# A change to a kernel

A Trainium2 kernel in Tile. Each change is traced through the code before it is run; then its result is given, and at the end why.

## The reference

~~~python
import numpy as np
import jax
import jax.numpy as jnp
def _softmax(x, axis=-1):
    return jax.nn.softmax(x, axis=axis)
def _gelu(x):
    return jax.nn.gelu(x, approximate=True)
def _silu(x):
    return jax.nn.silu(x)
def _sigmoid(x):
    return jax.nn.sigmoid(x)
def _layernorm(x, axis=-1, eps=1e-05):
    m = jnp.mean(x, axis=axis, keepdims=True)
    v = jnp.var(x, axis=axis, keepdims=True)
    return (x - m) / jnp.sqrt(v + eps)
def _scatter_add(tgt, idx, src, axis=0):
    return tgt.at[idx].add(src)
def _segment_sum(src, seg, n):
    return jax.ops.segment_sum(src, seg, n)
kernel_name = 'mk_xattn_ffn_d1_seqx_r4_dacac5'
def setup_inputs(seed: int=0):
    np.random.seed(seed)
    _w = jnp.asarray
    def _rec_inputs():
        import jax
        import jax.numpy as jnp
        _rk = jax.random.key(seed)
        x = 7.22e-05 + 1 * jax.random.normal(jax.random.fold_in(_rk, 1), (16, 128, 512), jnp.float32)
        _lenS = 128 - jax.random.randint(jax.random.fold_in(_rk, 7), (16,), 0, max(1, 128 // 4) + 1, jnp.int32)
        _lenS2 = 128 - jax.random.randint(jax.random.fold_in(_rk, 8), (16,), 0, max(1, 128 // 4) + 1, jnp.int32)
        _ctx_512P = jax.random.normal(jax.random.fold_in(_rk, 11), (16, 16, 128), jnp.float32)
        _ctx_512c = jax.random.dirichlet(jax.random.fold_in(_rk, 511), 0.3 * jnp.ones((16,), jnp.float32), (16, 128))
        _ctx_512t = jnp.einsum('bsk,bkd->bsd', _ctx_512c, _ctx_512P)
        _ctx_512t = _ctx_512t * jax.lax.rsqrt(jnp.mean(jnp.square(_ctx_512t)) + 1e-12) * 0.953939
        ctx_512 = -0.000514642 + 1.00011 * (_ctx_512t + 0.3 * jax.random.normal(jax.random.fold_in(_rk, 611), (16, 128, 128), jnp.float32))
        return (x, ctx_512)
    x, ctx_512 = _rec_inputs()
    def _L0_xattn_setup():
        import jax, jax.numpy as jnp
        import numpy as np
        import math
        NUM_Q_HEADS = 32
        NUM_KV_HEADS = 8
        key = jax.random.key(seed)
        k1, k2, k3 = jax.random.split(key, 3)
        B, S, E = (2, 512, 512)
        kv_E = NUM_KV_HEADS * (E // NUM_Q_HEADS)
        q = jax.random.normal(k1, (B, S, E), dtype=jnp.float32)
        k = jax.random.normal(k2, (B, S, kv_E), dtype=jnp.float32)
        v = jax.random.normal(k3, (B, S, kv_E), dtype=jnp.float32)
        return {'q': q, 'k': k, 'v': v}
    _L0_xattn_all = _L0_xattn_setup()
    _L0_xattn_in = {k: v for k, v in _L0_xattn_all.items() if k in ()}
    del _L0_xattn_all
    def _L0_ffn_setup():
        import jax, jax.numpy as jnp
        import numpy as np
        from jax import lax
        TOP_K = 8
        N_GROUP = 8
        TOPK_GROUP = 4
        SCALING = 2.5
        def _gate(x_flat, gate_weight, e_bias):
            T = x_flat.shape[0]
            E = gate_weight.shape[0]
            logits = x_flat @ gate_weight.T
            scores = jax.nn.sigmoid(logits)
            sfc = scores + e_bias
            grp = sfc.reshape(T, N_GROUP, E // N_GROUP)
            group_scores = lax.top_k(grp, 2)[0].sum(-1)
            _, gidx = lax.top_k(group_scores, TOPK_GROUP)
            rows = jnp.arange(T)[:, None]
            group_mask = jnp.zeros((T, N_GROUP), sfc.dtype).at[rows, gidx].set(1.0)
            score_mask = jnp.repeat(group_mask, E // N_GROUP, axis=1)
            masked = jnp.where(score_mask > 0, sfc, 0.0)
            _, tidx = lax.top_k(masked, TOP_K)
            tw = jnp.take_along_axis(scores, tidx, axis=1)
            tw = tw / (tw.sum(-1, keepdims=True) + 1e-20)
            tw = tw * SCALING
            return (tidx, tw)
        key = jax.random.key(seed)
        ks = jax.random.split(key, 9)
        B, S, D, I, E = (1, 256, 512, 256, 32)
        s = 0.02
        return {'hidden_states': jax.random.normal(ks[0], (B, S, D), jnp.float32), 'gate_weight': jax.random.normal(ks[1], (E, D), jnp.float32) * s, 'e_bias': jnp.zeros((E,), jnp.float32), 'w1': jax.random.normal(ks[2], (E, I, D), jnp.float32) * s, 'w2': jax.random.normal(ks[3], (E, D, I), jnp.float32) * s, 'w3': jax.random.normal(ks[4], (E, I, D), jnp.float32) * s, 'shared_w1': jax.random.normal(ks[5], (I, D), jnp.float32) * s, 'shared_w2': jax.random.normal(ks[6], (D, I), jnp.float32) * s, 'shared_w3': jax.random.normal(ks[7], (I, D), jnp.float32) * s}
    _L0_ffn_all = _L0_ffn_setup()
    _L0_ffn_in = {k: v for k, v in _L0_ffn_all.items() if k in ('gate_weight', 'e_bias', 'w1', 'w2', 'w3', 'shared_w1', 'shared_w2', 'shared_w3')}
    del _L0_ffn_all
    return {'x': x, 'ctx_512': ctx_512, 'L0_ffn_gate_weight': _L0_ffn_in['gate_weight'], 'L0_ffn_e_bias': _L0_ffn_in['e_bias'], 'L0_ffn_w1': _L0_ffn_in['w1'], 'L0_ffn_w2': _L0_ffn_in['w2'], 'L0_ffn_w3': _L0_ffn_in['w3'], 'L0_ffn_shared_w1': _L0_ffn_in['shared_w1'], 'L0_ffn_shared_w2': _L0_ffn_in['shared_w2'], 'L0_ffn_shared_w3': _L0_ffn_in['shared_w3']}
def reference(x, ctx_512, L0_ffn_gate_weight, L0_ffn_e_bias, L0_ffn_w1, L0_ffn_w2, L0_ffn_w3, L0_ffn_shared_w1, L0_ffn_shared_w2, L0_ffn_shared_w3):
    import jax
    import jax.numpy as jnp
    def _L0_xattn_ref(q, k, v):
        import jax, jax.numpy as jnp
        import numpy as np
        import math
        NUM_Q_HEADS = 32
        NUM_KV_HEADS = 8
        B, S, E = q.shape
        H, KV = (NUM_Q_HEADS, NUM_KV_HEADS)
        D = E // H
        G = H // KV
        scale = math.sqrt(D)
        qh = q.reshape(B, S, KV, G, D).transpose(0, 2, 3, 1, 4)
        kh = k.reshape(B, S, KV, D).transpose(0, 2, 1, 3)
        vh = v.reshape(B, S, KV, D).transpose(0, 2, 1, 3)
        scores = jnp.einsum('bkgsd,bktd->bkgst', qh, kh) / scale
        weights = jax.nn.softmax(scores, axis=-1)
        out = jnp.einsum('bkgst,bktd->bkgsd', weights, vh)
        return out.transpose(0, 3, 1, 2, 4).reshape(B, S, E)
    def _L0_ffn_ref(hidden_states, gate_weight, e_bias, w1, w2, w3, shared_w1, shared_w2, shared_w3):
        import jax, jax.numpy as jnp
        import numpy as np
        from jax import lax
        TOP_K = 8
        N_GROUP = 8
        TOPK_GROUP = 4
        SCALING = 2.5
        def _gate(x_flat, gate_weight, e_bias):
            T = x_flat.shape[0]
            E = gate_weight.shape[0]
            logits = x_flat @ gate_weight.T
            scores = jax.nn.sigmoid(logits)
            sfc = scores + e_bias
            grp = sfc.reshape(T, N_GROUP, E // N_GROUP)
            group_scores = lax.top_k(grp, 2)[0].sum(-1)
            _, gidx = lax.top_k(group_scores, TOPK_GROUP)
            rows = jnp.arange(T)[:, None]
            group_mask = jnp.zeros((T, N_GROUP), sfc.dtype).at[rows, gidx].set(1.0)
            score_mask = jnp.repeat(group_mask, E // N_GROUP, axis=1)
            masked = jnp.where(score_mask > 0, sfc, 0.0)
            _, tidx = lax.top_k(masked, TOP_K)
            tw = jnp.take_along_axis(scores, tidx, axis=1)
            tw = tw / (tw.sum(-1, keepdims=True) + 1e-20)
            tw = tw * SCALING
            return (tidx, tw)
        B, S, D = hidden_states.shape
        E = w1.shape[0]
        x = hidden_states.reshape(-1, D)
        T = x.shape[0]
        tidx, tw = _gate(x, gate_weight, e_bias)
        rows = jnp.arange(T)[:, None]
        comb = jnp.zeros((T, E), x.dtype).at[rows, tidx].set(tw)
        g = jnp.einsum('td,eid->tei', x, w1)
        u = jnp.einsum('td,eid->tei', x, w3)
        a = jax.nn.silu(g) * u
        routed = jnp.einsum('tei,edi,te->td', a, w2, comb)
        sh = jax.nn.silu(x @ shared_w1.T) * (x @ shared_w3.T) @ shared_w2.T
        out = routed + sh
        return out.reshape(B, S, D)
    x = x + _L0_xattn_ref(_layernorm(x, axis=-1), ctx_512, ctx_512)
    x = x + _L0_ffn_ref(_layernorm(x, axis=-1), L0_ffn_gate_weight, L0_ffn_e_bias, L0_ffn_w1, L0_ffn_w2, L0_ffn_w3, L0_ffn_shared_w1, L0_ffn_shared_w2, L0_ffn_shared_w3)
    return x
~~~

## The kernel

This version passes the check below.

~~~python
from contextlib import ExitStack
import concourse.bass as bass
import concourse.tile as tile
from concourse import mybir
from concourse.bass import ts
from concourse.masks import make_identity
from concourse._compat import with_exitstack
F32 = mybir.dt.float32
AF = mybir.ActivationFunctionType
ALU = mybir.AluOpType
AX = mybir.AxisListType
PSUM = bass.MemoryType.PSUM
P = 128
EPS = 1e-5
HD = 16
G = 4
NG = 8
TOPK_GROUP = 4
SCALING = 2.5
LOWEST = -3.4e38
@with_exitstack
def tile_xattn_moe(
    ctx: ExitStack,
    tc: tile.TileContext,
    x: bass.AP,
    c: bass.AP,
    cT: bass.AP,
    gwT: bass.AP,
    e_bias: bass.AP,
    w1: bass.AP,
    w3: bass.AP,
    w2: bass.AP,
    sw1: bass.AP,
    sw3: bass.AP,
    sw2: bass.AP,
    out: bass.AP,
):
    nc = tc.nc
    B, S, D = x.shape
    E, _, ND, I = w1.shape
    NI = I // P
    KV = D // HD // G
    NT = B
    NTB = NT // 4
    TB = 512
    GE = E // NG
    const = ctx.enter_context(tc.tile_pool(name="const", bufs=1))
    xpool = ctx.enter_context(tc.tile_pool(name="xp", bufs=1))
    xnp = ctx.enter_context(tc.tile_pool(name="xnp", bufs=3))
    wp = ctx.enter_context(tc.tile_pool(name="wp", bufs=2))
    ps_tr = ctx.enter_context(tc.tile_pool(name="ps_tr", bufs=1, space=PSUM))
    ident = const.tile([P, P], F32, name="ident")
    make_identity(nc, ident)
    xs = [xpool.tile([P, D], F32, tag=f"x{b}", name=f"x{b}") for b in range(B)]
    xnT = [
        xpool.tile([P, ND, TB], F32, tag=f"xnT{k}", name=f"xnT{k}") for k in range(NTB)
    ]
    def layernorm_stats(b, mv):
        st = xnp.tile([P, 6], F32, tag="st", name="st")
        nc.vector.bn_stats(st, xs[b])
        nc.vector.bn_aggr(mv[:, b, :], st)
    def layernorm_rstd(mv, rstd):
        ve = xnp.tile([P, B], F32, tag="ve", name="ve")
        nc.vector.tensor_scalar(ve, mv[:, :, 1], EPS, None, ALU.add)
        sd = xnp.tile([P, B], F32, tag="sd", name="sd")
        nc.scalar.activation(sd, ve, AF.Sqrt)
        r0 = xnp.tile([P, B], F32, tag="r0", name="r0")
        nc.vector.reciprocal(r0, sd)
        h = xnp.tile([P, B], F32, tag="h", name="h")
        nc.vector.tensor_tensor(h, r0, r0, ALU.mult)
        nc.vector.tensor_tensor(h, h, ve, ALU.mult)
        nc.vector.tensor_scalar(h, h, -0.5, 1.5, ALU.mult, ALU.add)
        nc.vector.tensor_tensor(rstd, r0, h, ALU.mult)
    def normalized_T(b, mv, rstd, dst):
        xn = xnp.tile([P, D], F32, tag="xn", name="xn")
        nc.vector.tensor_scalar(
            xn, xs[b], mv[:, b, 0:1], rstd[:, b : b + 1], ALU.subtract, ALU.mult
        )
        tr = ps_tr.tile([P, ND, P], F32, tag="tr", name="tr")
        for k in range(ND):
            nc.tensor.transpose(tr[:, k, :], xn[:, ts(k, P)], ident)
        nc.scalar.copy(dst, tr)
    wtiles = {}
    def load_weights(e):
        a, g, o = (sw1, sw3, sw2) if e < 0 else (w1[e], w3[e], w2[e])
        t1 = wp.tile([P, ND, I], F32, tag="w1", name="w1t")
        nc.sync.dma_start(t1, a)
        t3 = wp.tile([P, ND, I], F32, tag="w3", name="w3t")
        nc.sync.dma_start(t3, g)
        t2 = wp.tile([P, NI, D], F32, tag="w2", name="w2t")
        nc.sync.dma_start(t2, o)
        wtiles[e] = (t1, t3, t2)
    with ExitStack() as ph:
        kpool = ph.enter_context(tc.tile_pool(name="kp", bufs=1))
        ap2 = ph.enter_context(tc.tile_pool(name="ap2", bufs=2))
        ap3 = ph.enter_context(tc.tile_pool(name="ap3", bufs=3))
        ps_sc = ph.enter_context(tc.tile_pool(name="ps_sc", bufs=3, space=PSUM))
        ps_pT = ph.enter_context(tc.tile_pool(name="ps_pT", bufs=2, space=PSUM))
        ps_o = ph.enter_context(tc.tile_pool(name="ps_o", bufs=2, space=PSUM))
        NKB = 3
        kbds = []
        for i in range(NKB):
            kb = kpool.tile([P, ND, 2 * G, P], F32, tag=f"kbd{i}", name=f"kbd{i}")
            (nc.gpsimd if i else nc.vector).memset(kb, 0.0)
            kbds.append(kb)
        cn = kpool.tile([P, B, KV * HD], F32, name="cn")
        def load_keys(b):
            src = cT[b].rearrange("(n k d) t -> d k n t", n=ND, k=2)
            for j in range(2 * G):
                nc.sync.dma_start(
                    kbds[b % NKB][j * HD : (j + 1) * HD, :, j, :], src[:, j // G]
                )
        for b in range(B):
            nc.sync.dma_start(xs[b], x[b])
            if b == 3:
                load_keys(0)
                nc.sync.dma_start(cn[:, 0:4, :], c[0:4].rearrange("b t e -> t b e"))
        for b in range(4, B, 4):
            nc.sync.dma_start(
                cn[:, b : b + 4, :], c[b : b + 4].rearrange("b t e -> t b e")
            )
        mv1 = const.tile([P, B, 2], F32, name="mv1")
        rstd1 = const.tile([P, B], F32, name="rstd1")
        for b in range(B):
            layernorm_stats(b, mv1)
        layernorm_rstd(mv1, rstd1)
        qTs, vas, scs, pTs, os = {}, {}, {}, {}, {}
        def prepare(b):
            if b + 1 < B:
                load_keys(b + 1)
            va = ap3.tile([P, KV, HD + 1], F32, tag="va", name="va")
            nc.gpsimd.memset(va[:, :, HD : HD + 1], 1.0)
            nc.gpsimd.tensor_copy(
                va[:, :, 0:HD], cn[:, b, :].rearrange("p (k d) -> p k d", d=HD)
            )
            qT = ap2.tile([P, ND, P], F32, tag="qT", name="qT")
            normalized_T(b, mv1, rstd1, qT)
            qTs[b], vas[b] = qT, va
        def scores(b, k):
            sc = ps_sc.tile([P, G, P], F32, tag="sc", name="sc")
            nc.tensor.matmul(
                sc,
                lhsT=qTs[b][:, k // 2, :],
                rhs=kbds[b % NKB][:, k // 2, (k % 2) * G : (k % 2 + 1) * G, :],
                start=True,
                stop=True,
            )
            mx = ap3.tile([P, G], F32, tag="mx", name="mx")
            nc.vector.tensor_reduce(mx, sc, AX.X, ALU.max)
            ex = ap3.tile([P, G, P], F32, tag="ex", name="ex")
            nc.vector.tensor_tensor(
                ex, sc, mx.unsqueeze(2).to_broadcast([P, G, P]), ALU.subtract
            )
            nc.scalar.activation(ex, ex, AF.Exp, scale=1.0 / HD**0.5)
            scs[b, k] = ex
        def transposed(b, k):
            ex = scs.pop((b, k))
            pp = ps_pT.tile([P, G, P], F32, tag="pp", name="pp")
            for g in range(G):
                nc.tensor.transpose(pp[:, g, :], ex[:, g, :], ident)
            pT = ap3.tile([P, G, P], F32, tag="pT", name="pT")
            nc.scalar.copy(pT, pp)
            pTs[b, k] = pT
        HK = KV // 2
        def values(b, k):
            pT = pTs.pop((b, k))
            if k % HK == 0:
                os[b] = ps_o.tile([P, HK, G, HD + 1], F32, tag="o", name="o")
            o = os[b]
            for g in range(G):
                nc.tensor.matmul(
                    o[:, k % HK, g, :],
                    lhsT=pT[:, g, :],
                    rhs=vas[b][:, k, :],
                    start=True,
                    stop=True,
                )
            if k % HK == HK - 1:
                of = o.rearrange("p k g e -> p (k g) e")
                ri = ap2.tile([P, HK * G], F32, tag="ri", name="ri")
                nc.vector.reciprocal(ri, of[:, :, HD])
                at = ap2.tile([P, HK * G, HD], F32, tag="at", name="at")
                nc.vector.tensor_tensor(
                    at,
                    of[:, :, 0:HD],
                    ri.unsqueeze(2).to_broadcast([P, HK * G, HD]),
                    ALU.mult,
                )
                half = xs[b][:, ts(k // HK, HK * G * HD)]
                nc.gpsimd.tensor_tensor(
                    half, half, at.rearrange("p h d -> p (h d)"), ALU.add
                )
        items = [(b, k) for b in range(B) for k in range(KV)]
        prepare(0)
        for i in range(len(items) + 3):
            if i < len(items):
                b, k = items[i]
                if k == KV // 2 and b + 1 < B:
                    prepare(b + 1)
                scores(b, k)
            if 0 <= i - 2 < len(items):
                transposed(*items[i - 2])
            if 0 <= i - 3 < len(items):
                values(*items[i - 3])
    gw = const.tile([P, ND, E], F32, name="gw")
    nc.sync.dma_start(gw, gwT)
    eb = const.tile([P, E], F32, name="eb")
    nc.sync.dma_start(eb, e_bias.to_broadcast([P, E]))
    load_weights(-1)
    load_weights(0)
    tri = const.tile([P, NG, NG], F32, name="tri")
    nc.gpsimd.memset(tri, 0.0)
    for i in range(1, NG):
        nc.gpsimd.memset(tri[:, i, 0:i], 1.0)
    ps_gate = ctx.enter_context(tc.tile_pool(name="ps_gate", bufs=1, space=PSUM))
    mv2 = const.tile([P, B, 2], F32, name="mv2")
    rstd2 = const.tile([P, B], F32, name="rstd2")
    for b in range(B):
        layernorm_stats(b, mv2)
    layernorm_rstd(mv2, rstd2)
    lg = ps_gate.tile([P, NT, E], F32, name="lg")
    for b in range(B):
        cols = ts(b % 4, P)
        normalized_T(b, mv2, rstd2, xnT[b // 4][:, :, cols])
        for k in range(ND):
            nc.tensor.matmul(
                lg[:, b, :],
                lhsT=xnT[b // 4][:, k, cols],
                rhs=gw[:, k, :],
                start=(k == 0),
                stop=(k == ND - 1),
            )
    comb = const.tile([P, NT, E], F32, name="comb")
    def route():
        with tc.tile_pool(name="rt", bufs=1) as rt:
            def new(shape, name):
                return rt.tile(shape, F32, tag=name, name=name)
            sg = new([P, NT, E], "sg")
            nc.scalar.activation(sg, lg, AF.Sigmoid)
            sf = new([P, NT, E], "sf")
            nc.vector.tensor_tensor(
                sf, sg, eb.unsqueeze(1).to_broadcast([P, NT, E]), ALU.add
            )
            NQ = NT * NG
            pair = sf.rearrange("p t (q a r) -> p (t q a) r", a=2, r=2)
            hi = new([P, NQ, 2], "hi")
            lo = new([P, NQ, 2], "lo")
            nc.vector.tensor_tensor(
                hi.rearrange("p q a -> p (q a)"), pair[:, :, 0], pair[:, :, 1], ALU.max
            )
            nc.vector.tensor_tensor(
                lo.rearrange("p q a -> p (q a)"), pair[:, :, 0], pair[:, :, 1], ALU.min
            )
            top = new([P, NQ], "top")
            nc.vector.tensor_tensor(top, hi[:, :, 0], hi[:, :, 1], ALU.max)
            s1 = new([P, NQ], "s1")
            nc.vector.tensor_tensor(s1, hi[:, :, 0], hi[:, :, 1], ALU.min)
            s2 = new([P, NQ], "s2")
            nc.vector.tensor_tensor(s2, lo[:, :, 0], lo[:, :, 1], ALU.max)
            nc.vector.tensor_tensor(s1, s1, s2, ALU.max)
            gs = new([P, NT, NG], "gs")
            nc.vector.tensor_tensor(gs.rearrange("p t q -> p (t q)"), top, s1, ALU.add)
            full = [P, NT, NG, NG]
            gj = gs.unsqueeze(2).to_broadcast(full)
            gi = gs.unsqueeze(3).to_broadcast(full)
            gt = new(full, "gt")
            nc.vector.tensor_tensor(gt, gj, gi, ALU.is_gt)
            eq = new(full, "eq")
            nc.vector.tensor_tensor(eq, gj, gi, ALU.is_equal)
            nc.vector.tensor_tensor(
                eq, eq, tri.unsqueeze(1).to_broadcast(full), ALU.mult
            )
            nc.vector.tensor_tensor(gt, gt, eq, ALU.add)
            gm = new([P, NQ], "gm")
            nc.vector.tensor_reduce(
                gm, gt.rearrange("p t i j -> p (t i) j"), AX.X, ALU.add
            )
            nc.vector.tensor_scalar(gm, gm, TOPK_GROUP - 0.5, None, ALU.is_lt)
            ms = new([P, NT, E], "ms")
            nc.vector.tensor_tensor(
                ms.rearrange("p t (q r) -> p (t q) r", r=GE),
                sf.rearrange("p t (q r) -> p (t q) r", r=GE),
                gm.unsqueeze(2).to_broadcast([P, NQ, GE]),
                ALU.mult,
            )
            nc.vector.tensor_scalar(ms, ms, 0.0, None, ALU.add)
            t8 = new([P, NT, 8], "t8")
            rp = new([P, NT, E], "rp")
            for t in range(NT):
                nc.vector.max(t8[:, t, :], ms[:, t, :])
                nc.vector.match_replace(rp[:, t, :], t8[:, t, :], ms[:, t, :], LOWEST)
            nc.vector.tensor_tensor(rp, rp, ms, ALU.is_lt)
            nc.vector.tensor_tensor(rp, rp, sg, ALU.mult)
            sm = new([P, NT], "sm")
            nc.vector.tensor_reduce(sm, rp, AX.X, ALU.add)
            nc.vector.tensor_scalar(sm, sm, 1e-20, None, ALU.add)
            nc.vector.reciprocal(sm, sm)
            nc.vector.tensor_tensor(
                comb, rp, sm.unsqueeze(2).to_broadcast([P, NT, E]), ALU.mult
            )
            nc.vector.tensor_scalar(comb, comb, SCALING, None, ALU.mult)
    fp = ctx.enter_context(tc.tile_pool(name="fp", bufs=3))
    ps_g = ctx.enter_context(tc.tile_pool(name="ps_g", bufs=2, space=PSUM))
    ps_u = ctx.enter_context(tc.tile_pool(name="ps_u", bufs=2, space=PSUM))
    ps_y = ctx.enter_context(tc.tile_pool(name="ps_y", bufs=2, space=PSUM))
    acts = {}
    def up(e, k):
        t1, t3, _ = wtiles[e]
        a = fp.tile([P, NI, TB], F32, tag="a", name="a")
        for i in range(NI):
            g = ps_g.tile([P, TB], F32, tag="g", name="g")
            u = ps_u.tile([P, TB], F32, tag="u", name="u")
            for w, acc in ((t1, g), (t3, u)):
                for d in range(ND):
                    nc.tensor.matmul(
                        acc,
                        lhsT=w[:, d, ts(i, P)],
                        rhs=xnT[k][:, d, :],
                        start=(d == 0),
                        stop=(d == ND - 1),
                    )
            sl = fp.tile([P, TB], F32, tag="sl", name="sl")
            nc.scalar.activation(sl, g, AF.Silu)
            nc.vector.tensor_tensor(a[:, i, :], sl, u, ALU.mult)
        acts[e, k] = a
    def down(e, k):
        a = acts.pop((e, k))
        t2 = wtiles[e][2]
        for j in range(4):
            b = 4 * k + j
            y = ps_y.tile([P, D], F32, tag="y", name="y")
            for i in range(NI):
                nc.tensor.matmul(
                    y,
                    lhsT=a[:, i, ts(j, P)],
                    rhs=t2[:, i, :],
                    start=(i == 0),
                    stop=(i == NI - 1),
                )
            if e < 0:
                nc.vector.tensor_tensor(xs[b], y, xs[b], ALU.add)
            else:
                nc.vector.scalar_tensor_tensor(
                    xs[b], y, comb[:, b, e : e + 1], xs[b], ALU.mult, ALU.add
                )
            if e == E - 1:
                nc.sync.dma_start(out[b], xs[b])
    steps = [(e, k) for e in range(-1, E) for k in range(NTB)]
    for n in range(len(steps) + 1):
        if n < len(steps):
            e, k = steps[n]
            up(e, k)
        if n == 0:
            route()
        if n > 0:
            e, k = steps[n - 1]
            down(e, k)
            if k == NTB - 1 and e + 2 < E:
                load_weights(e + 2)
def kernel(
    x,
    ctx_512,
    L0_ffn_gate_weight,
    L0_ffn_e_bias,
    L0_ffn_w1,
    L0_ffn_w2,
    L0_ffn_w3,
    L0_ffn_shared_w1,
    L0_ffn_shared_w2,
    L0_ffn_shared_w3,
):
    import numpy as np
    import concourse.bacc as bacc
    from concourse.bass_utils import run_bass_kernel_spmd
    def rows_inner(w):
        w = np.asarray(w)
        *lead, rows, k = w.shape
        w = w.reshape(*lead, rows, k // P, P)
        n = len(lead)
        return np.ascontiguousarray(w.transpose(*range(n), n + 2, n + 1, n))
    c = np.ascontiguousarray(ctx_512)
    ins = {
        "x": np.ascontiguousarray(x),
        "c": c,
        "cT": np.ascontiguousarray(c.transpose(0, 2, 1)),
        "gwT": rows_inner(L0_ffn_gate_weight),
        "e_bias": np.ascontiguousarray(L0_ffn_e_bias).reshape(1, -1),
        "w1": rows_inner(L0_ffn_w1),
        "w3": rows_inner(L0_ffn_w3),
        "w2": rows_inner(L0_ffn_w2),
        "sw1": rows_inner(L0_ffn_shared_w1),
        "sw3": rows_inner(L0_ffn_shared_w3),
        "sw2": rows_inner(L0_ffn_shared_w2),
    }
    nc = bacc.Bacc("TRN2", target_bir_lowering=False, num_devices=1)
    arrays, args = {}, []
    for name, a in ins.items():
        arrays[f"in_{name}_dram"] = a
        args.append(
            nc.dram_tensor(
                f"in_{name}_dram", a.shape, mybir.dt.from_np(a.dtype), kind="ExternalInput"
            ).ap()
        )
    args.append(
        nc.dram_tensor("out_0_dram", ins["x"].shape, F32, kind="ExternalOutput").ap()
    )
    with tile.TileContext(nc) as tc:
        tile_xattn_moe(tc, *args)
    r = run_bass_kernel_spmd(nc, [arrays], core_ids=[0])
    return r.results[0]["out_0_dram"]
~~~

## The check

Each version is built for the chip and then run in the instruction-level simulator with its race detector on. The run must end, and the outputs must be finite and agree with the reference within bounds. A version can fail by a data race, a semaphore race, a deadlock, NaN or inf, wrong values, a read of memory that it has not written, or a refusal by the build. The simulator fills memory that was never written with NaN and refuses most reads of bytes that still belong to an earlier tile. Tile gives a tile its slot at its first write; tiles of one tag take their slots in the order in which the code first writes them, while other ready work may be reordered; a deadlock over slots is found when the kernel is built.

## Change 1, to the kernel above

~~~diff
--- before.py
+++ after.py
@@ -1,4 +1,4 @@
-from contextlib import ExitStack
+from contextlib import ExitStack, nullcontext
 import concourse.bass as bass
 import concourse.tile as tile
 from concourse import mybir
@@ -6,10 +6,13 @@
 from concourse.masks import make_identity
 from concourse._compat import with_exitstack
 F32 = mybir.dt.float32
+F16 = mybir.dt.float16
+I32 = mybir.dt.int32
 AF = mybir.ActivationFunctionType
 ALU = mybir.AluOpType
 AX = mybir.AxisListType
 PSUM = bass.MemoryType.PSUM
+DRAM = bass.MemoryType.DRAM
 P = 128
 EPS = 1e-5
 HD = 16
@@ -18,6 +21,8 @@
 TOPK_GROUP = 4
 SCALING = 2.5
 LOWEST = -3.4e38
+TOPK = 8
+NW = 3
 @with_exitstack
 def tile_xattn_moe(
     ctx: ExitStack,
@@ -44,10 +49,11 @@
     NTB = NT // 4
     TB = 512
     GE = E // NG
+    NQT = 160
     const = ctx.enter_context(tc.tile_pool(name="const", bufs=1))
     xpool = ctx.enter_context(tc.tile_pool(name="xp", bufs=1))
     xnp = ctx.enter_context(tc.tile_pool(name="xnp", bufs=3))
-    wp = ctx.enter_context(tc.tile_pool(name="wp", bufs=2))
+    dram = ctx.enter_context(tc.tile_pool(name="dram", bufs=1, space=DRAM))
     ps_tr = ctx.enter_context(tc.tile_pool(name="ps_tr", bufs=1, space=PSUM))
     ident = const.tile([P, P], F32, name="ident")
     make_identity(nc, ident)
@@ -80,16 +86,7 @@
         for k in range(ND):
             nc.tensor.transpose(tr[:, k, :], xn[:, ts(k, P)], ident)
         nc.scalar.copy(dst, tr)
-    wtiles = {}
-    def load_weights(e):
-        a, g, o = (sw1, sw3, sw2) if e < 0 else (w1[e], w3[e], w2[e])
-        t1 = wp.tile([P, ND, I], F32, tag="w1", name="w1t")
-        nc.sync.dma_start(t1, a)
-        t3 = wp.tile([P, ND, I], F32, tag="w3", name="w3t")
-        nc.sync.dma_start(t3, g)
-        t2 = wp.tile([P, NI, D], F32, tag="w2", name="w2t")
-        nc.sync.dma_start(t2, o)
-        wtiles[e] = (t1, t3, t2)
+        return xn
     with ExitStack() as ph:
         kpool = ph.enter_context(tc.tile_pool(name="kp", bufs=1))
         ap2 = ph.enter_context(tc.tile_pool(name="ap2", bufs=2))
@@ -206,22 +203,81 @@
     nc.sync.dma_start(gw, gwT)
     eb = const.tile([P, E], F32, name="eb")
     nc.sync.dma_start(eb, e_bias.to_broadcast([P, E]))
-    load_weights(-1)
-    load_weights(0)
     tri = const.tile([P, NG, NG], F32, name="tri")
     nc.gpsimd.memset(tri, 0.0)
     for i in range(1, NG):
         nc.gpsimd.memset(tri[:, i, 0:i], 1.0)
-    ps_gate = ctx.enter_context(tc.tile_pool(name="ps_gate", bufs=1, space=PSUM))
+    wp = ctx.enter_context(tc.tile_pool(name="wp", bufs=1))
+    wup = [wp.tile([P, 2, ND, I], F32, name=f"wup{r}") for r in range(NW)]
+    wdn = [wp.tile([P, NI, D], F32, name=f"wdn{r}") for r in range(NW)]
+    sup = wp.tile([P, 2, ND, I], F32, name="sup")
+    sdn = wp.tile([P, NI, D], F32, name="sdn")
+    nc.sync.dma_start(sup[:, 0], sw1)
+    nc.sync.dma_start(sup[:, 1], sw3)
+    nc.sync.dma_start(sdn, sw2)
+    rows = dram.tile([NT * P, D + E], F32, name="rows")
+    ps_gu = ctx.enter_context(tc.tile_pool(name="ps_gu", bufs=2, space=PSUM))
+    ps_y = ctx.enter_context(tc.tile_pool(name="ps_y", bufs=2, space=PSUM))
+    early = ctx.enter_context(ExitStack())
+    ps_rt = early.enter_context(tc.tile_pool(name="ps_rt", bufs=1, space=PSUM))
+    rc = ctx.enter_context(tc.tile_pool(name="rc", bufs=1))
+    ints = early.enter_context(tc.tile_pool(name="ints", bufs=2))
+    def iota(shape, pattern, base, mult, dtype, name):
+        i = ints.tile(shape, I32, tag="i", name="i")
+        nc.gpsimd.iota(i, pattern, base=base, channel_multiplier=mult)
+        f = rc.tile(shape, dtype, name=name)
+        nc.gpsimd.tensor_copy(f, i)
+        return f
+    slot_r = iota([P, P], [[1, P]], 0, 0, F16, "slot_r")
+    tile_q = iota([P, NQT], [[1, NQT]], 0, 0, F16, "tile_q")
+    expert = iota([P, E], [[1, E]], 0, 0, F32, "expert")
+    expert_p = iota([E, P], [[0, P]], 0, 1, F16, "expert_p")
+    token1 = iota([P, NT], [[P, NT]], 1, 1, F32, "token1")
+    slot_r1 = iota([P, P], [[1, P]], 1, 0, F16, "slot_r1")
+    ident16 = rc.tile([P, P], F16, name="ident16")
+    nc.gpsimd.tensor_copy(ident16, ident)
+    token_e = rc.tile([P, 2, E, E], F16, name="token_e")
+    for b in range(2):
+        nc.gpsimd.iota(
+            token_ei := ints.tile([P, E, E], I32, tag="i", name="i"),
+            [[0, E], [0, E]],
+            base=1 + b * P,
+            channel_multiplier=1,
+        )
+        nc.gpsimd.tensor_copy(token_e[:, b], token_ei)
+        nc.gpsimd.affine_select(
+            token_e[:, b],
+            token_e[:, b],
+            [[1, E], [-1, E]],
+            ALU.is_equal,
+            0.0,
+            base=0,
+            channel_multiplier=0,
+        )
+    ones = rc.tile([P, P], F16, name="ones")
+    nc.gpsimd.memset(ones, 1.0)
+    before = rc.tile([P, P], F16, name="before")
+    nc.gpsimd.memset(before, 0.0)
+    nc.gpsimd.affine_select(
+        before, before, [[-1, P]], ALU.is_ge, 1.0, base=0, channel_multiplier=1
+    )
+    upto = rc.tile([P, P], F16, name="upto")
+    nc.gpsimd.memset(upto, 0.0)
+    nc.gpsimd.affine_select(
+        upto, upto, [[-1, P]], ALU.is_gt, 1.0, base=0, channel_multiplier=1
+    )
+    before_tile = rc.tile([E, E], F16, name="before_tile")
+    nc.gpsimd.tensor_scalar(before_tile, before[0:E, 0:E], float(P), None, ALU.mult)
     mv2 = const.tile([P, B, 2], F32, name="mv2")
     rstd2 = const.tile([P, B], F32, name="rstd2")
     for b in range(B):
         layernorm_stats(b, mv2)
     layernorm_rstd(mv2, rstd2)
-    lg = ps_gate.tile([P, NT, E], F32, name="lg")
+    lg = ps_rt.tile([P, NT, E], F32, tag="rank", name="lg")
     for b in range(B):
         cols = ts(b % 4, P)
-        normalized_T(b, mv2, rstd2, xnT[b // 4][:, :, cols])
+        xn = normalized_T(b, mv2, rstd2, xnT[b // 4][:, :, cols])
+        nc.sync.dma_start(rows[ts(b, P), 0:D], xn)
         for k in range(ND):
             nc.tensor.matmul(
                 lg[:, b, :],
@@ -230,102 +286,259 @@
                 start=(k == 0),
                 stop=(k == ND - 1),
             )
-    comb = const.tile([P, NT, E], F32, name="comb")
+    token = const.tile([P, NQT], I32, name="token")
+    owner = const.tile([P, NQT], F32, name="owner")
+    load_e = const.tile([P, 2, NQT], I32, name="load_e")
     def route():
-        with tc.tile_pool(name="rt", bufs=1) as rt:
-            def new(shape, name):
-                return rt.tile(shape, F32, tag=name, name=name)
-            sg = new([P, NT, E], "sg")
-            nc.scalar.activation(sg, lg, AF.Sigmoid)
-            sf = new([P, NT, E], "sf")
-            nc.vector.tensor_tensor(
-                sf, sg, eb.unsqueeze(1).to_broadcast([P, NT, E]), ALU.add
-            )
-            NQ = NT * NG
-            pair = sf.rearrange("p t (q a r) -> p (t q a) r", a=2, r=2)
-            hi = new([P, NQ, 2], "hi")
-            lo = new([P, NQ, 2], "lo")
-            nc.vector.tensor_tensor(
-                hi.rearrange("p q a -> p (q a)"), pair[:, :, 0], pair[:, :, 1], ALU.max
-            )
-            nc.vector.tensor_tensor(
-                lo.rearrange("p q a -> p (q a)"), pair[:, :, 0], pair[:, :, 1], ALU.min
-            )
-            top = new([P, NQ], "top")
-            nc.vector.tensor_tensor(top, hi[:, :, 0], hi[:, :, 1], ALU.max)
-            s1 = new([P, NQ], "s1")
-            nc.vector.tensor_tensor(s1, hi[:, :, 0], hi[:, :, 1], ALU.min)
-            s2 = new([P, NQ], "s2")
-            nc.vector.tensor_tensor(s2, lo[:, :, 0], lo[:, :, 1], ALU.max)
-            nc.vector.tensor_tensor(s1, s1, s2, ALU.max)
-            gs = new([P, NT, NG], "gs")
-            nc.vector.tensor_tensor(gs.rearrange("p t q -> p (t q)"), top, s1, ALU.add)
-            full = [P, NT, NG, NG]
-            gj = gs.unsqueeze(2).to_broadcast(full)
-            gi = gs.unsqueeze(3).to_broadcast(full)
-            gt = new(full, "gt")
-            nc.vector.tensor_tensor(gt, gj, gi, ALU.is_gt)
-            eq = new(full, "eq")
-            nc.vector.tensor_tensor(eq, gj, gi, ALU.is_equal)
-            nc.vector.tensor_tensor(
-                eq, eq, tri.unsqueeze(1).to_broadcast(full), ALU.mult
-            )
-            nc.vector.tensor_tensor(gt, gt, eq, ALU.add)
-            gm = new([P, NQ], "gm")
-            nc.vector.tensor_reduce(
-                gm, gt.rearrange("p t i j -> p (t i) j"), AX.X, ALU.add
-            )
-            nc.vector.tensor_scalar(gm, gm, TOPK_GROUP - 0.5, None, ALU.is_lt)
-            ms = new([P, NT, E], "ms")
-            nc.vector.tensor_tensor(
-                ms.rearrange("p t (q r) -> p (t q) r", r=GE),
-                sf.rearrange("p t (q r) -> p (t q) r", r=GE),
-                gm.unsqueeze(2).to_broadcast([P, NQ, GE]),
-                ALU.mult,
-            )
-            nc.vector.tensor_scalar(ms, ms, 0.0, None, ALU.add)
-            t8 = new([P, NT, 8], "t8")
-            rp = new([P, NT, E], "rp")
-            for t in range(NT):
-                nc.vector.max(t8[:, t, :], ms[:, t, :])
-                nc.vector.match_replace(rp[:, t, :], t8[:, t, :], ms[:, t, :], LOWEST)
-            nc.vector.tensor_tensor(rp, rp, ms, ALU.is_lt)
-            nc.vector.tensor_tensor(rp, rp, sg, ALU.mult)
-            sm = new([P, NT], "sm")
-            nc.vector.tensor_reduce(sm, rp, AX.X, ALU.add)
-            nc.vector.tensor_scalar(sm, sm, 1e-20, None, ALU.add)
-            nc.vector.reciprocal(sm, sm)
-            nc.vector.tensor_tensor(
-                comb, rp, sm.unsqueeze(2).to_broadcast([P, NT, E]), ALU.mult
-            )
-            nc.vector.tensor_scalar(comb, comb, SCALING, None, ALU.mult)
-    fp = ctx.enter_context(tc.tile_pool(name="fp", bufs=3))
-    ps_g = ctx.enter_context(tc.tile_pool(name="ps_g", bufs=2, space=PSUM))
-    ps_u = ctx.enter_context(tc.tile_pool(name="ps_u", bufs=2, space=PSUM))
-    ps_y = ctx.enter_context(tc.tile_pool(name="ps_y", bufs=2, space=PSUM))
+        rt = early.enter_context(tc.tile_pool(name="rt", bufs=1))
+        oh = early.enter_context(tc.tile_pool(name="oh", bufs=3))
+        def new(shape, name, dtype=F32):
+            return rt.tile(shape, dtype, tag=name, name=name)
+        sg = new([P, NT, E], "sg")
+        nc.scalar.activation(sg, lg, AF.Sigmoid)
+        sf = new([P, NT, E], "sf")
+        nc.vector.tensor_tensor(
+            sf, sg, eb.unsqueeze(1).to_broadcast([P, NT, E]), ALU.add
+        )
+        NQ = NT * NG
+        pair = sf.rearrange("p t (q a r) -> p (t q a) r", a=2, r=2)
+        hi = new([P, NQ, 2], "hi")
+        lo = new([P, NQ, 2], "lo")
+        nc.vector.tensor_tensor(
+            hi.rearrange("p q a -> p (q a)"), pair[:, :, 0], pair[:, :, 1], ALU.max
+        )
+        nc.vector.tensor_tensor(
+            lo.rearrange("p q a -> p (q a)"), pair[:, :, 0], pair[:, :, 1], ALU.min
+        )
+        top = new([P, NQ], "top")
+        nc.vector.tensor_tensor(top, hi[:, :, 0], hi[:, :, 1], ALU.max)
+        s1 = new([P, NQ], "s1")
+        nc.vector.tensor_tensor(s1, hi[:, :, 0], hi[:, :, 1], ALU.min)
+        s2 = new([P, NQ], "s2")
+        nc.vector.tensor_tensor(s2, lo[:, :, 0], lo[:, :, 1], ALU.max)
+        nc.vector.tensor_tensor(s1, s1, s2, ALU.max)
+        gs = new([P, NT, NG], "gs")
+        nc.vector.tensor_tensor(gs.rearrange("p t q -> p (t q)"), top, s1, ALU.add)
+        full = [P, NT, NG, NG]
+        gj = gs.unsqueeze(2).to_broadcast(full)
+        gi = gs.unsqueeze(3).to_broadcast(full)
+        gt = new(full, "gt")
+        nc.vector.tensor_tensor(gt, gj, gi, ALU.is_gt)
+        eq = new(full, "eq")
+        nc.vector.tensor_tensor(eq, gj, gi, ALU.is_equal)
+        nc.vector.tensor_tensor(
+            eq, eq, tri.unsqueeze(1).to_broadcast(full), ALU.mult
+        )
+        nc.vector.tensor_tensor(gt, gt, eq, ALU.add)
+        gm = new([P, NQ], "gm")
+        nc.vector.tensor_reduce(
+            gm, gt.rearrange("p t i j -> p (t i) j"), AX.X, ALU.add
+        )
+        nc.vector.tensor_scalar(gm, gm, TOPK_GROUP - 0.5, None, ALU.is_lt)
+        ms = new([P, NT, E], "ms")
+        nc.vector.tensor_tensor(
+            ms.rearrange("p t (q r) -> p (t q) r", r=GE),
+            sf.rearrange("p t (q r) -> p (t q) r", r=GE),
+            gm.unsqueeze(2).to_broadcast([P, NQ, GE]),
+            ALU.mult,
+        )
+        nc.vector.tensor_scalar(ms, ms, 0.0, None, ALU.add)
+        t8 = new([P, NT, 8], "t8")
+        rp = new([P, NT, E], "rp")
+        for t in range(NT):
+            nc.vector.max(t8[:, t, :], ms[:, t, :])
+            nc.vector.match_replace(rp[:, t, :], t8[:, t, :], ms[:, t, :], LOWEST)
+        comb = new([P, NT, E], "comb")
+        nc.vector.tensor_tensor(comb, rp, ms, ALU.is_lt)
+        nc.vector.tensor_tensor(comb, comb, sg, ALU.mult)
+        sm = new([P, NT], "sm")
+        nc.vector.tensor_reduce(sm, comb, AX.X, ALU.add)
+        nc.vector.tensor_scalar(sm, sm, 1e-20, None, ALU.add)
+        nc.vector.reciprocal(sm, sm)
+        nc.vector.tensor_tensor(
+            comb, comb, sm.unsqueeze(2).to_broadcast([P, NT, E]), ALU.mult
+        )
+        nc.vector.tensor_scalar(comb, comb, SCALING, None, ALU.mult)
+        nc.sync.dma_start(rows.rearrange("(t p) d -> p t d", p=P)[:, :, D:], comb)
+        sel = new([P, NT, E], "sel", F16)
+        nc.vector.tensor_tensor(sel, rp, ms, ALU.is_lt)
+        small = ps_rt.tile([P, 512], F32, tag="small", name="count")
+        count = small[0:E, 0:1]
+        for b in range(NT):
+            nc.tensor.matmul(
+                count,
+                lhsT=sel[:, b, :],
+                rhs=ones[:, 0:1],
+                start=(b == 0),
+                stop=(b == NT - 1),
+            )
+        ni = new([E, 1], "ni", I32)
+        nc.vector.tensor_scalar(ni, count, float(P - 1), None, ALU.add)
+        nc.vector.tensor_scalar(ni, ni, 7, None, ALU.arith_shift_right)
+        tiles = new([E, 1], "tiles", F16)
+        nc.vector.tensor_copy(tiles, ni)
+        rank = ps_rt.tile([P, NT, E], F32, tag="rank", name="rank")
+        nc.tensor.matmul(rank, lhsT=before, rhs=sel, start=True, stop=False)
+        for b in range(NT - 1):
+            nc.tensor.matmul(
+                rank[:, b + 1 :, :],
+                lhsT=ones,
+                rhs=sel[:, b : b + 1, :].to_broadcast([P, NT - 1 - b, E]),
+                start=False,
+                stop=False,
+            )
+        nc.tensor.matmul(
+            rank,
+            lhsT=tiles.to_broadcast([E, P]),
+            rhs=before_tile.unsqueeze(1).to_broadcast([E, NT, E]),
+            start=False,
+            stop=True,
+        )
+        key = new([P, NT, E], "key")
+        nc.vector.scalar_tensor_tensor(key, rank, 1.0, sel, ALU.add, ALU.mult)
+        small = ps_rt.tile([P, 512], F32, tag="small", name="ends")
+        end_p = small[0:E, 0:1]
+        nc.tensor.matmul(end_p, lhsT=upto[0:E, 0:E], rhs=tiles, start=True, stop=True)
+        end = new([E, 1], "end")
+        nc.vector.tensor_copy(end, end_p)
+        begin = new([E, 1], "begin")
+        nc.vector.tensor_tensor(begin, end, tiles, ALU.subtract)
+        past = new([E, NQT], "past", F16)
+        nc.vector.tensor_scalar(past, tile_q[0:E, :], end, None, ALU.is_ge)
+        mine = new([E, NQT], "mine", F16)
+        nc.vector.scalar_tensor_tensor(
+            mine, tile_q[0:E, :], begin, past, ALU.is_ge, ALU.subtract
+        )
+        small = ps_rt.tile([P, 512], F32, tag="small", name="owners")
+        owner_p = small[:, 0:NQT]
+        nc.tensor.matmul(owner_p, lhsT=expert_p, rhs=mine, start=True, stop=True)
+        nc.vector.tensor_copy(owner, owner_p)
+        nc.vector.tensor_copy(load_e[:, 0, :], owner)
+        nc.gpsimd.memset(load_e[:, 1, 0:NW], 1)
+        nc.vector.tensor_tensor(
+            load_e[:, 1, NW:], owner[:, NW:], owner[:, : NQT - NW], ALU.not_equal
+        )
+        count16 = new([E, 1], "count16", F16)
+        nc.vector.tensor_copy(count16, count)
+        small = ps_rt.tile([P, 512], F32, tag="small", name="lasts")
+        nc.tensor.matmul(
+            small[:, 0:E],
+            lhsT=count16.to_broadcast([E, P]),
+            rhs=ident16[0:E, 0:E],
+            start=True,
+            stop=False,
+        )
+        nc.tensor.matmul(
+            small[:, 0:E],
+            lhsT=tiles.to_broadcast([E, P]),
+            rhs=before_tile,
+            start=False,
+            stop=True,
+        )
+        last_slot = new([P, E], "last_slot")
+        nc.vector.tensor_copy(last_slot, small[:, 0:E])
+        pad = new([P, 2, E], "pad")
+        for b in range(2):
+            nc.vector.scalar_tensor_tensor(
+                pad[:, b, :],
+                last_slot,
+                token1[:, b : b + 1],
+                rank[:, b, :],
+                ALU.add,
+                ALU.subtract,
+            )
+        nc.vector.scalar_tensor_tensor(
+            pad, sel[:, 0:2, :], 4096.0, pad, ALU.mult, ALU.add
+        )
+        padT = ps_rt.tile([E, P], F32, tag="tok", name="padT")
+        for b in range(2):
+            for e in range(E):
+                hp = oh.tile([P, P], F16, tag="hp", name="hp")
+                nc.vector.tensor_scalar(
+                    hp, slot_r1, pad[:, b, e : e + 1], None, ALU.is_equal
+                )
+                nc.tensor.matmul(
+                    padT,
+                    lhsT=token_e[:, b, e, :],
+                    rhs=hp,
+                    start=(b == 0 and e == 0),
+                    stop=(b == 1 and e == E - 1),
+                )
+        pad16 = new([E, P], "pad16", F16)
+        nc.vector.tensor_tensor(pad16, padT, slot_r1[0:E, :], ALU.subtract)
+        single = new([E, 1], "single")
+        nc.vector.tensor_scalar(single, tiles, 1.0, None, ALU.is_equal)
+        mine1 = new([E, NQT], "mine1", F16)
+        nc.vector.tensor_scalar(mine1, mine, single, None, ALU.mult)
+        small = ps_rt.tile([P, 512], F32, tag="small", name="fills")
+        nc.tensor.matmul(small[:, 0:NQT], lhsT=pad16, rhs=mine1, start=True, stop=True)
+        fill = new([P, NQT], "fill")
+        nc.vector.tensor_scalar(fill, small[:, 0:NQT], token1[:, 0:1], None, ALU.add)
+        slots = new([P, NT, TOPK], "slots")
+        for b in range(NT):
+            nc.vector.max(slots[:, b, :], key[:, b, :])
+        si = new([P, NT, TOPK], "si", I32)
+        nc.vector.tensor_scalar(si, slots, -1.0, None, ALU.add)
+        qi = new([P, NT, TOPK], "qi", I32)
+        nc.vector.tensor_scalar(qi, si, 7, None, ALU.arith_shift_right)
+        nc.vector.tensor_scalar(si, si, P - 1, None, ALU.bitwise_and)
+        sq = new([P, NT, TOPK], "sq")
+        nc.vector.tensor_copy(sq, qi)
+        sr = new([P, NT, TOPK], "sr")
+        nc.vector.tensor_copy(sr, si)
+        tok = ps_rt.tile([P, NQT], F32, tag="tok", name="tok")
+        for b in range(NT):
+            hr = oh.tile([P, TOPK, P], F16, tag="hr", name="hr")
+            hq = oh.tile([P, TOPK, NQT], F16, tag="hq", name="hq")
+            for k in range(TOPK):
+                nc.vector.tensor_scalar(
+                    hr[:, k, :],
+                    slot_r,
+                    sr[:, b, k : k + 1],
+                    token1[:, b : b + 1],
+                    ALU.is_equal,
+                    ALU.mult,
+                )
+                nc.vector.tensor_scalar(
+                    hq[:, k, :], tile_q, sq[:, b, k : k + 1], None, ALU.is_equal
+                )
+                nc.tensor.matmul(
+                    tok,
+                    lhsT=hr[:, k, :],
+                    rhs=hq[:, k, :],
+                    start=(b == 0 and k == 0),
+                    stop=(b == NT - 1 and k == TOPK - 1),
+                )
+        empty = new([P, NQT], "empty")
+        nc.vector.tensor_scalar(empty, tok, 0.5, None, ALU.is_lt)
+        nc.vector.tensor_tensor(fill, fill, empty, ALU.mult)
+        nc.vector.tensor_tensor(fill, fill, tok, ALU.add)
+        nc.vector.tensor_scalar(token, fill, -1.0, 0.0, ALU.add, ALU.max)
+        nc.vector.scalar_tensor_tensor(
+            owner, empty, 1000.0, owner, ALU.mult, ALU.add
+        )
+    fp = early.enter_context(tc.tile_pool(name="fp", bufs=2))
     acts = {}
-    def up(e, k):
-        t1, t3, _ = wtiles[e]
-        a = fp.tile([P, NI, TB], F32, tag="a", name="a")
+    def shared_up(k):
+        a = fp.tile([P, NI, TB], F32, tag="sa", name="sa")
         for i in range(NI):
-            g = ps_g.tile([P, TB], F32, tag="g", name="g")
-            u = ps_u.tile([P, TB], F32, tag="u", name="u")
-            for w, acc in ((t1, g), (t3, u)):
+            g = ps_gu.tile([P, TB], F32, tag="gu", name="g")
+            u = ps_gu.tile([P, TB], F32, tag="gu", name="u")
+            for w, acc in ((0, g), (1, u)):
                 for d in range(ND):
                     nc.tensor.matmul(
                         acc,
-                        lhsT=w[:, d, ts(i, P)],
+                        lhsT=sup[:, w, d, ts(i, P)],
                         rhs=xnT[k][:, d, :],
                         start=(d == 0),
                         stop=(d == ND - 1),
                     )
-            sl = fp.tile([P, TB], F32, tag="sl", name="sl")
+            sl = fp.tile([P, TB], F32, tag="ssl", name="ssl")
             nc.scalar.activation(sl, g, AF.Silu)
             nc.vector.tensor_tensor(a[:, i, :], sl, u, ALU.mult)
-        acts[e, k] = a
-    def down(e, k):
-        a = acts.pop((e, k))
-        t2 = wtiles[e][2]
+        acts[k] = a
+    def shared_down(k):
+        a = acts.pop(k)
         for j in range(4):
             b = 4 * k + j
             y = ps_y.tile([P, D], F32, tag="y", name="y")
@@ -333,30 +546,122 @@
                 nc.tensor.matmul(
                     y,
                     lhsT=a[:, i, ts(j, P)],
-                    rhs=t2[:, i, :],
+                    rhs=sdn[:, i, :],
                     start=(i == 0),
                     stop=(i == NI - 1),
                 )
-            if e < 0:
-                nc.vector.tensor_tensor(xs[b], y, xs[b], ALU.add)
-            else:
-                nc.vector.scalar_tensor_tensor(
-                    xs[b], y, comb[:, b, e : e + 1], xs[b], ALU.mult, ALU.add
-                )
-            if e == E - 1:
-                nc.sync.dma_start(out[b], xs[b])
-    steps = [(e, k) for e in range(-1, E) for k in range(NTB)]
-    for n in range(len(steps) + 1):
-        if n < len(steps):
-            e, k = steps[n]
-            up(e, k)
-        if n == 0:
-            route()
-        if n > 0:
-            e, k = steps[n - 1]
-            down(e, k)
-            if k == NTB - 1 and e + 2 < E:
-                load_weights(e + 2)
+            nc.vector.tensor_tensor(xs[b], y, xs[b], ALU.add)
+            nc.sync.dma_start(out[b], xs[b])
+    route()
+    for k in range(NTB + 1):
+        if k < NTB:
+            shared_up(k)
+        if k > 0:
+            shared_down(k - 1)
+    early.close()
+    NTILES = (NT * P * TOPK + E * (P - 1)) // P
+    tp = ctx.enter_context(tc.tile_pool(name="tp", bufs=3))
+    ps_a = ctx.enter_context(tc.tile_pool(name="ps_a", bufs=1, space=PSUM))
+    ps_x = ctx.enter_context(tc.tile_pool(name="ps_x", bufs=2, space=PSUM))
+    flat = out.rearrange("b s d -> (b s) d")
+    xg, xT, al, last = {}, {}, {}, []
+    def fetch(q):
+        r = q % NW
+        with tc.issue_after(last[0]) if last else nullcontext():
+            _, (e, new_e) = nc.values_load_multi_w_load_instructions(
+                load_e[0:1, :, q],
+                engines=[mybir.EngineType.SP],
+                min_val=0,
+                max_val=E - 1,
+                skip_runtime_bounds_check_because="experts' numbers and flags",
+                bass_reorder=False,
+            )
+        for dst, src in ((wup[r][:, 0], w1), (wup[r][:, 1], w3), (wdn[r], w2)):
+            dma = nc.sync.dma_start(
+                dst,
+                src[bass.ds(e, 1)].rearrange("o p a b -> (o p) a b"),
+                cond=new_e,
+                bounds_check="skip_entire_dma",
+            )
+        last[:] = [dma.ins]
+        t = tp.tile([P, D + E], F32, tag="xg", name="xg")
+        nc.gpsimd.indirect_dma_start(
+            out=t,
+            out_offset=None,
+            in_=rows[:, :],
+            in_offset=bass.IndirectOffsetOnAxis(ap=token[:, q : q + 1], axis=0),
+        )
+        xg[q] = t
+    def turn(q):
+        tr = ps_x.tile([P, ND, P], F32, tag="trx", name="trx")
+        for k in range(ND):
+            nc.tensor.transpose(tr[:, k, :], xg[q][:, ts(k, P)], ident)
+        t = tp.tile([P, ND, P], F32, tag="xT", name="xT")
+        nc.scalar.copy(t, tr)
+        xT[q] = t
+    def up(q):
+        gu = ps_gu.tile([P, 2, I], F32, tag="gu", name="gu")
+        for d in range(ND):
+            nc.tensor.matmul(
+                gu,
+                lhsT=xT[q][:, d, :],
+                rhs=wup[q % NW][:, :, d, :],
+                start=(d == 0),
+                stop=(d == ND - 1),
+            )
+        del xT[q]
+        sl = tp.tile([P, I], F32, tag="sl", name="sl")
+        nc.scalar.activation(sl, gu[:, 0, :], AF.Silu)
+        a = tp.tile([P, I], F32, tag="a", name="a")
+        nc.vector.tensor_tensor(a, sl, gu[:, 1, :], ALU.mult)
+        own = tp.tile([P, E], F32, tag="own", name="own")
+        wt = tp.tile([P, 1], F32, tag="wt", name="wt")
+        nc.vector.scalar_tensor_tensor(
+            own,
+            expert,
+            owner[:, q : q + 1],
+            xg.pop(q)[:, D:],
+            ALU.is_equal,
+            ALU.mult,
+            accum_out=wt,
+        )
+        al[q] = a, wt
+    def down(q):
+        a, wt = al.pop(q)
+        at = ps_a.tile([P, NI, P], F32, tag="at", name="at")
+        for i in range(NI):
+            nc.tensor.transpose(at[:, i, :], a[:, ts(i, P)], ident)
+        aT = tp.tile([P, NI, P], F32, tag="aT", name="aT")
+        nc.vector.tensor_copy(aT, at)
+        y = ps_y.tile([P, D], F32, tag="y", name="y")
+        for i in range(NI):
+            nc.tensor.matmul(
+                y,
+                lhsT=aT[:, i, :],
+                rhs=wdn[q % NW][:, i, :],
+                start=(i == 0),
+                stop=(i == NI - 1),
+            )
+        yw = tp.tile([P, D], F32, tag="yw", name="yw")
+        nc.scalar.activation(yw, y, AF.Copy, scale=wt)
+        nc.gpsimd.indirect_dma_start(
+            out=flat,
+            out_offset=bass.IndirectOffsetOnAxis(ap=token[:, q : q + 1], axis=0),
+            in_=yw,
+            in_offset=None,
+            compute_op=ALU.add,
+            bounds_check=NT * P - 1,
+            oob_is_err=True,
+        )
+    for n in range(-2, NTILES + 1):
+        if 0 <= n + 1 < NTILES:
+            turn(n + 1)
+        if 0 <= n < NTILES:
+            up(n)
+        if n - 1 >= 0:
+            down(n - 1)
+        if n + 2 < NTILES:
+            fetch(n + 2)
 def kernel(
     x,
     ctx_512,
~~~

### Trace

1. The hunks, in order.
- Imports and constants: `nullcontext`, `F16`, `I32`, `DRAM`, `TOPK = 8`, `NW = 3`, `NQT = 160`.
- Pool `wp` leaves the top; a DRAM pool `dram` enters.
- `load_weights` goes; `normalized_T` returns `xn`.
- New SBUF pools `wp` (`wup`, `wdn`, `sup`, `sdn`), `rc`, `ints`; DRAM tile `rows` [2048, 544]; PSUM pools `ps_gu`, `ps_y`, `ps_rt`; iota and mask constants; `lg` takes tag "rank"; `xn` is stored to `rows`.
- `route` opens `rt` and `oh` on `early`, writes `comb` to `rows`, and builds `token`, `owner`, `load_e` through PSUM tags "small", "rank", "tok". `fp` becomes `bufs=2`; `shared_up` and `shared_down` replace `up` and `down`.
- `out[b]` is stored after the shared expert; `early.close()`; pools `tp`, `ps_a`, `ps_x`; `fetch`, `turn`, `up`, `down` over `NTILES` tiles with a gather and an accumulating scatter.

2. PSUM banks. Before `early.close()`: `ps_tr` 1, "gu" 2, "y" 2, "rank" 1, "small" 1, "tok" 1 (`tok` 640 bytes), total 8 of 8. After: 1 + 2 + 2, "at" 1, "trx" 2, total 8. Both fit. The new `gu` output is 2 × 256 = 512 columns and `rank` is 16 × 32 = 512, one bank each.

3. SBUF per partition while `early` is open. `xs` 32 KiB and `xnT` 32 KiB: 64. `wp`: 3 × 8 + 3 × 4 + 8 + 4 = 48. `xnp`: about 7. `const`: `ident` 0.5, `gw` 0.5, `token` and `owner` 1.25, `load_e` 1.25, small tiles 0.8, about 4.3. `rc`: `token_e` 4096 bytes plus about 2.2 KiB, about 6.2. `ints`: 2 × 4 = 8. `rt`: `sg`, `sf`, `ms`, `rp`, `comb`, `key` 12; `gt`, `eq` 8; `hi`, `lo`, `sel` 3; eleven tiles of 512 bytes 5.5; `fill`, `empty` 1.25; the rest about 1.8; about 31.5. `oh`: 3 × (256 + 2048 + 2560) bytes = 14.25. `fp`: 2 × (4 + 2) = 12. The sum is about 195 KiB. The Trainium skill, "SBUF — State Buffer", gives about 208 KiB usable, which leaves some 13 KiB. After the close `tp` needs about 25 KiB against 66 freed.

4. Pool order. The pools open as `ps_rt` (early), `rc` (ctx), `ints`, `rt`, `oh`, `fp` (early). `early.close()` releases `fp`, `oh`, `rt`, `ints`, then `ps_rt`. Within SBUF these are the last four opened, above `rc`; within PSUM `ps_rt` is the last opened. The release is last-in first-out per memory, though `rc` was opened after `ps_rt`. `up` later reads `expert` from `rc`, which stays open.

5. One-slot PSUM tags. Is any tile read after its slot passes on? "rank": `lg` is read only by the Sigmoid, before `rank` is written. "tok": `padT` is read by `pad16` before `tok` is written. "small": `count = small[0:E, 0:1]` is the first tile. The second tile, "ends", is first written by `nc.tensor.matmul(end_p, lhsT=upto[0:E, 0:E], rhs=tiles, ...)`, read by `tensor_copy(end, end_p)`. The third, "owners", is written by `matmul(owner_p, lhsT=expert_p, rhs=mine)`. Only afterwards stands `nc.vector.tensor_copy(count16, count)`, a read of the first tile. `ps_rt` has `bufs=1`, so "ends" gets the slot only when `count` is released, after `count16` is copied.

6. Does that close a cycle? The `count16` copy needs the `count` matmuls and a fresh `rt` tile `count16`, nothing from "ends" or "owners". Its producers: `sel`, `ones`, the sixteen matmuls. None waits on the "small" slot beyond the first tile. Tile may reorder ready work, so the schedule is: `count` matmuls, `ni`, `count16` copy, release, "ends", `end`, release, "owners", copy to `owner`, release, "lasts" (reads `count16`), `last_slot`, "fills". Tiles of the tag are still first written in code order. The late read is hoisted past the blocked `end` copy, and no cycle forms.

7. `rank` accumulation. The first matmul has `start=True` and writes all 512 columns on 128 partitions, so every bit is set; for b = 0 the add covers blocks 1..15, for b = 14 block 15 only. `before[p, j]` is 1 for p < j, so `rank` counts earlier tokens; the last matmul adds 128 × the tiles of earlier experts. `before_tile` holds 0 or 128 and `tiles` at most 16, exact in fp16; `count16` and `token1` products reach at most 2048, also exact. All matmul pairs in `route` are fp16 with fp16.

8. Counts. `NTILES = (16384 + 4064) // 128 = 159`, below `NQT = 160`. `ni = count + 127` is an exact integer, shifted by 7. `slots - 1` is at most 20479, giving tile and row. Each slot receives one token, so `tok` is token + 1 or 0.

9. Are scatter indices unique in a tile? The Trainium skill, "DMA: Bandwidth & Descriptors", says repeated destinations in one indirect scatter lose additions. Empty rows use `fill`. For a one-tile expert with count c, an unselected token among the first 256 gets `pad` = c + token1 − (selected before it), so c + 1, c + 2, and on, distinct; at least 128 are unselected, enough for rows c+1..128. Selected tokens are pushed off by 4096. `fill` = pad16 + (r + 1) = that token + 1. For an expert with several tiles the last tile holds tokens with index ≥ 128, while `fill` = r + 1 gives token r ≤ 127. Unused tiles take tokens 0..127. Indices stay distinct and within 0..2047, and `owner + 1000` makes `wt` zero on empty rows; `load_e` copied `owner` before that.

10. Weight ring. At n = −2, −1, 0: `fetch(0)`, `fetch(1)`, `fetch(2)` fill slots 0, 1, 2 with flag 1 from the memset. At n = 1: `turn(2)`, `up(1)`, `down(0)`, then `fetch(3)` overwrites slot 0 after its readers `up(0)` and `down(0)`. At n = 156 `fetch(158)` uses slot 2 after `down(155)`; n = 159 runs `down(158)`. The flag compares `owner[q]` with `owner[q − 3]`, the expert resident in that slot, so a skip leaves the right weights. Tag "xg": at `fetch(n+2)` only `xg[n+1]` is still unread, within 3 slots.

11. DRAM order. `rows` is fully written (columns 0:512 per batch, 512:544 from `comb`) before the gathers, and is a pool tile. The scatters add into `flat`, a view of `out`, after the stores `out[b]`, and 159 scatters overlap in rows. The same DMA page warns that an accumulate beside another access of the same bytes loses writes unless a semaphore wait orders them. No wait is printed; the order rests on Tile tracking the accesses to `out`, and the lines that do so are not printed.

12. Weighing. No printed line gives a fault that is certain. The late read of `count` looked like a slot deadlock and closes because the copy depends on nothing behind the slot. Possible faults, by order met: a refusal of the conditional DMA, register load or an fp16 operand, then a race on `out`. The riskiest access is the accumulating scatter; its uniqueness is closed by `fill, small[:, 0:NQT], token1[:, 0:1]` and its ordering by Tile's dependency tracking. The forecast is a pass, with moderate confidence.

Verdict before the run: it passes the check (chance of passing: 55 in 100).

### Result

The version passed the check. It also gave the right result on a Trainium2 chip.

## Why change 1 passed

A near version gave wrong values:

~~~text
output 0 (16, 128, 512): relative error 2.638e-02 (under 2e-2 is asked for); farthest at (11, 91, 263): -0.15847769379615784 for 0.0532476007938385
~~~

From that version to this one:

~~~diff
--- before.py
+++ after.py
@@ -655,6 +655,4 @@
         )
     for n in range(-2, NTILES + 1):
-        if n + 2 < NTILES:
-            fetch(n + 2)
         if 0 <= n + 1 < NTILES:
             turn(n + 1)
@@ -663,4 +661,6 @@
         if n - 1 >= 0:
             down(n - 1)
+        if n + 2 < NTILES:
+            fetch(n + 2)
 def kernel(
     x,
~~~

The tightest place is the weight ring. With `NW = 3`, `fetch(n + 2)` writes slot (n + 2) % 3, which equals (n − 1) % 3, the slot that `down(n - 1)` reads through `rhs=wdn[q % NW][:, i, :]`. The rule comes from the code: `wdn[r]` is one persistent tile, and a read sees the last write traced before it. The passing loop ends with `if n + 2 < NTILES: fetch(n + 2)`, after `down(n - 1)`, so tile n − 1 still finds its own `w2`.

The near version puts the fetch first. At n = 1, `fetch(3)` targets `wdn[0]` before `down(0)` reads it. `wup` is unharmed, because `up(n - 1)` ran one trip earlier. The DMA has `cond=new_e`, so it overwrites only where `owner[q + 3]` differs from `owner[q]`, which means up to the last three tiles of each expert. Those tiles multiply their activations by another expert's `w2`. The write and the read are ordered and the bytes are valid weights, so the result is finite and wrong, with no race.

This fits a relative error of 2.638e-02 against 2e-2. The token at (11, 91) likely sits in such a tile; the message names none. The near version on a chip: not run.

The trace in hindsight. Step 10 decided it: `fetch(3)` follows `down(0)`. Step 12 ranked the scatter riskiest, while the near version breaks the ring.

False steps, none harmful:
- Step 3, "`tp` needs about 25 KiB": 3 × 9476 bytes, about 27.8 KiB.
- Step 4, "`ints`, `rt`, `oh`, `fp`": `fp` opens before `route()` is called, so the order is `ints`, `fp`, `rt`, `oh`, released in reverse.
- Step 10, "only `xg[n+1]` is still unread": `turn(n + 1)` has read it; the read in `up(n + 1)` remains.

Step 11 rested on unprinted tracking of `out`, step 6 on Tile hoisting the `count16` copy. The result settles both, and the doubts about refusal.

To carry over. When a software pipeline prefetches into a fixed ring of persistent tiles indexed by `q % NW`, work out which earlier trip shares the slot and check that its last reader is traced before the prefetch. Tile orders the accesses as written, so a misplaced fetch here gave wrong values and no race.
